# A change to a kernel

A Trainium2 kernel in raw Bass. Each change is traced through the code before it is run; then its result is given, and at the end why.

## The inputs

The reference program's inputs, by name, type and shape:

~~~text
x: float32 [16, 128, 256]
ctx_1024: float32 [16, 128, 256]
mask_1x1xSxS2_if1: int32 [1, 1, 128, 128]
mask_BxSxS2_fk0: float32 [16, 128, 128]
g_xattn: float32 [2]
g_ffn: float32 [2]
L0_xattn_Wq: float32 [256, 256]
L0_xattn_bq: float32 [256]
L0_xattn_Wk: float32 [256, 256]
L0_xattn_bk: float32 [256]
L0_xattn_Wv: float32 [256, 256]
L0_xattn_bv: float32 [256]
L0_xattn_Wo: float32 [256, 256]
L0_xattn_bo: float32 [256]
L0_ffn_Wg: float32 [8, 256, 256]
L0_ffn_Wu: float32 [8, 256, 256]
L0_ffn_Wd: float32 [8, 256, 256]
L0_ffn_Wr: float32 [256, 8]
L0_ffn_temperature: float32 [1]
L1_xattn_Wq: float32 [256, 256]
L1_xattn_bq: float32 [256]
L1_xattn_Wk: float32 [256, 256]
L1_xattn_bk: float32 [256]
L1_xattn_Wv: float32 [256, 256]
L1_xattn_bv: float32 [256]
L1_ffn_wg: float32 [256, 8]
L1_ffn_w1: float32 [8, 256, 1024]
L1_ffn_w2: float32 [8, 1024, 256]
~~~

## The kernel

This version passes the check below. Parts that the changes do not touch are left out, as marked.

~~~python
import math
from contextlib import ExitStack
import numpy as np
import concourse.bass as bass
from concourse import mybir
ALU = mybir.AluOpType
ACT = mybir.ActivationFunctionType
AX = mybir.AxisListType
F32 = mybir.dt.float32
F32R = mybir.dt.float32r
BF16 = mybir.dt.bfloat16
I32 = mybir.dt.int32
P = 128
B, S, D = 16, 128, 256
K2 = D // P
H, DH = 16, 16
T = B * S
GB = 4
G = B // GB
GT = GB * S
UNITS = 2 * GB
E = 8
I0 = 256
W2C = 6 * I0
F1 = 1024
# ... lines 26 to 34 stand in the diff
NEG = -1000000000.0
C_ID, C_TRI, C_ODD, C_IDX, C_REV, C_TOK, C_OWN = 0, 128, 256, 257, 257 + 128, 257 + 256, 257 + 260
C_N = 257 + 264
def constants():
    p = np.arange(P)
# ... lines 40 to 43 left out
    c[:, C_IDX:C_IDX + P] = np.tile(np.arange(E), P // E)
    c[:, C_REV:C_REV + P] = E - np.tile(np.arange(E), P // E)
# ... lines 46 to 48 left out
class Signal:
    def __init__(self, sem, per):
        self.sem, self.per = sem, per
    def credit(self, eng):
        eng.sem_inc(self.sem, self.per)
    def now(self, g, n):
        return g * self.per + (self.per + n)
    def before(self, g, n):
        return g * self.per + n
    def total(self, turns):
        return (turns + 1) * self.per
class Steps(Signal):
    def __init__(self, sem, per):
        super().__init__(sem, per)
        self.last = 0
    def done(self, ins):
        ins.then_inc(self.sem, 1)
        self.last += 1
        return self.last
def block_kernel(nc, x, ctxT, maskf, gx, gf, wa0, bcols, bv0, bo0, w0, wrs, temp, wa1, bv1,
                 w1, w2, const, out, slots, stop_after=4):
    with ExitStack() as ctx:
        def sem(name):
            return ctx.enter_context(nc.semaphore(name))
        def sb(name, cols, dt=F32):
            return ctx.enter_context(nc.sbuf_tensor(name, [P, cols], dt))
        psum = ctx.enter_context(nc.psum_tensor("psum", [P, 8, 512], F32))
        x_all = sb("x_all", B * ROW).rearrange("p (t c) -> p t c", c=ROW)
        cst = sb("cst", C_N)
        ident = cst[:, C_ID:C_ID + P]
        neg_ident = sb("neg_ident", P)
        parity = sb("parity", 2)
        ones_r = sb("ones_r", P, F32R)
        ones_b = sb("ones_b", P, BF16)
        tri_b = sb("tri_b", P, BF16)
        biasc = sb("biasc", 8)
# ... lines 85 to 91 stand in the diff
        w_exp = sb("w_exp", E * B).rearrange("p (e t) -> p e t", e=E)
        w_cur = [sb(f"w_cur{i}", B) for i in range(2)]
        tgate = sb("tgate", 4)
        arena = sb("arena", 36352, F32R)
        at = [0]
        def cut(cols):
            at[0] += cols
            assert at[0] <= 36352
# ... lines 100 to 102 left out
        wa = pair(4 * K2 * D)
        wa = [w.rearrange("p (m k n) -> p m k n", m=4, k=K2) for w in wa]
# ... lines 105 to 107 left out
        wr = [w.rearrange("p (l k n) -> p l k n", l=2, k=K2) for w in pair(2 * K2 * P)]
        mark = at[0]
        cT = [w.rearrange("p (k t) -> p k t", k=K2) for w in pair(K2 * GT)]
        xnT = [w.rearrange("p (k t) -> p k t", k=K2) for w in pair(K2 * GT)]
# ... lines 112 to 119 left out
        xnT_b = [w.rearrange("p (k t) -> p k t", k=K2) for w in pair(K2 * GT)]
# ... lines 121 to 126 left out
        work = sb("work", 9728)
        wat = [0]
        def fcut(cols):
            wat[0] += cols
            assert wat[0] <= 9728, wat
            return work[:, wat[0] - cols:wat[0]]
# ... lines 133 to 139 left out
        o_tok = fcut(D)
        xn = [fcut(D) for _ in range(2)]
        stats = fcut(2 * 6 * GB).rearrange("p (n s) -> p n s", s=6)
        mv = fcut(2 * 2 * GB).rearrange("p (n s) -> p n s", s=2)
        rstd, newton = fcut(2 * GB), fcut(2 * GB)
        mx = [fcut(8) for _ in range(2)]
        rden = fcut(H)
        wat[0] = fmark
        lgT = fcut(T)
        gu_s = [fcut(GT) for _ in range(2)]
        gu_h = [fcut(GT) for _ in range(2)]
        rt = [fcut(P) for _ in range(9)]
        rs = [fcut(B) for _ in range(4)]
        wat[0] = 0
# ... lines 154 to 160 stand in the diff
        wat[0] = fmark
        v1 = fcut(GB * D).rearrange("p (b n) -> p b n", b=GB)
# ... lines 163 to 178 stand in the diff
        xd = [fcut(D) for _ in range(2)]
        yo = [[fcut(D) for j in range(2)] for i in range(2)]
        out_idx = [sb(f"out_idx{i}", 2, I32) for i in range(2)]
        xs = x_all
        ps = psum
# ... lines 184 to 191 stand in the diff
                step(dve.scalar_tensor_tensor(r, u, 1.5, r, ALU.add, ALU.mult))
        def alone(eng):
            eng.sem_inc(s_passed, 1)
        s_const, s_small = sem("const_loaded"), sem("small_loaded")
        s_waraw = sem("attn_weights_loaded")
        s_x, s_c = sem("x_loaded"), sem("ctx_loaded")
        s_setup = Steps(sem("vector_setup_step"), 0)
# ... lines 199 to 229 left out
        vs = Steps(sem("vector_step"), VS1)
# ... lines 231 to 233 left out
        re_step = Steps(sem("routing_step"), 0)
# ... lines 235 to 243 left out
        as2 = Steps(sem("vector_step2"), 3 * NC2)
# ... lines 245 to 247 left out
        c3_hi, c3_lo = signal("ctx3_high", 1), signal("ctx3_low", 1)
        na, nat = signal("xn2_ready", GB), signal("xn2_transposed", GB)
        na_hi, na_lo = signal("xn2T_high", 2), signal("xn2T_low", 2)
        nb, nbt = signal("xn3_ready", GB), signal("xn3_transposed", GB)
        nb_hi, nb_lo = signal("xn3T_high", 2), signal("xn3T_low", 2)
        pk3, pv3, pq3 = signal("k1_projected", 2), signal("v1_projected", 2), signal("q1_projected", 2)
        k1_ok, v1_ok, q1_ok = signal("k1_ready", 2), signal("v1_ready", 2), signal("q1_ready", 2)
        s1 = signal("scores1_ready", 1)
        s1m, m1 = signal("scores1_masked", 1), signal("max1_ready", 1)
# ... lines 257 to 259 left out
        a1 = signal("attn1_ready", 2)
        x3 = signal("x3_ready", GB)
        l1, l1c, l1t = signal("logits1_ready", 1), signal("logits1_copied", 1), signal("logits1_transposed", 1)
        ex1, r1e = signal("gate_shift_ready", 1), signal("gate_exp_ready", 1)
# ... lines 264 to 269 stand in the diff
        xd_ok = signal("slots_normalised", 4)
        xd_t = signal("slots_transposed", 2)
        di_hi, di_lo = signal("slotsT_high", 2), signal("slotsT_low", 2)
        h1, h1_hi, h1_lo = signal("hidden_ready", 16), signal("hidden_high", 16), signal("hidden_low", 16)
# ... lines 274 to 278 left out
        ds4 = Steps(sem("vector_step4"), 2)
        block = ctx.enter_context(nc.Block())
        def two_seqs(t, c):
            return t[:, :, 2 * c * P:(2 * c + 2) * P].rearrange("p k (b t) -> p b k t", b=2)
        def slot_cols(t):
            return t.rearrange("p k (b t) -> p b k t", b=2)
        def in_bank(i):
            return ps[:, i, :].rearrange("p (b k t) -> p b k t", b=2, k=K2)
        @block.sync
        def _(sp):
            sp.dma_start(cst[:, :], const).then_inc(s_const, 16)
            sp.dma_start(x_all[:, 0:GB, 0:D], x[0:GB].rearrange("b s d -> s b d")).then_inc(s_x, 16)
            sp.dma_start(probs_raw := work[:, fmark:fmark + 4 * K2 * D].rearrange("p (m k n) -> p m k n", m=4, k=K2),
                         wa0.rearrange("m (k p) n -> p m k n", p=P)).then_inc(s_waraw, 16)
            sp.dma_start(c_in, ctxT[:, 0:GT].rearrange("(k p) t -> p k t", p=P)).then_inc(s_c, 16)
# ... lines 294 to 303 left out
            with sp.Fori(0, G - 1) as g:
# ... lines 305 to 310 left out
                sp.dma_start(x_all[:, bass.ds(g * GB + GB, GB), 0:D],
                             x[bass.ds(g * GB + GB, GB)].rearrange("b s d -> s b d")).then_inc(s_x, 16)
# ... lines 313 to 315 left out
            with sp.Fori(1, E // 2) as g:
                for i in range(2):
                    sp.wait_ge(w2_lo.sem, w2_lo.before(g, i + 1))
                    alone(sp)
                    sp.dma_start(raw[i], w0[bass.ds(2 * g + i, 1)].rearrange("e p n -> p (e n)")).then_inc(s_raw2[i], 16)
            sp.wait_ge(s_wexp, 1)
            sp.dma_start(wa1_raw, wa1.rearrange("m (k p) n -> p m k n", p=P)).then_inc(s_wa1, 16)
            sp.wait_ge(w2_lo.sem, w2_lo.total(E // 2))
            def loads(g):
                sp.wait_ge(c3_lo.sem, c3_lo.before(g, 1))
                alone(sp)
                sp.wait_ge(c3_hi.sem, c3_hi.before(g, 1))
                alone(sp)
                sp.dma_start(c_in, ctxT[:, bass.ds(g * GT, GT)].rearrange("(k p) t -> p k t", p=P)).then_inc(s_c3, 16)
                sp.wait_ge(s1m.sem, s1m.before(g, 1))
                alone(sp)
                sp.dma_start(mask, maskf[bass.ds(g * GB, GB)].rearrange("b q k -> q b k")).then_inc(s_m3, 16)
            def base_out(g):
                sp.wait_ge(x3.sem, x3.now(g, GB))
                alone(sp)
                sp.dma_start(out[bass.ds(g * GB, GB)].rearrange("b s d -> s b d"), x_all[:, bass.ds(g * GB, GB), 0:D]
                             ).then_inc(s_base, 16)
            loads(0)
            with sp.Fori(0, G - 1) as g:
                loads(g + 1)
                base_out(g)
            base_out(G - 1)
            sp.wait_ge(s_disp, 16 * B + 16)
            sp.wait_ge(s_base, 16 * (1 + G))
            def load4(i, e):
                sp.dma_start(raw4[i][:, 0, :].rearrange("p (k n) -> p k n", k=K2),
                             w1[e].rearrange("e (k p) n -> p (e k) n", p=P)).then_inc(s_raw4[i], 16)
                sp.dma_start(raw4[i][:, 1, :].rearrange("p (f n) -> p f n", f=8),
                             w2[e].rearrange("e (f p) n -> p (e f) n", p=P)).then_inc(s_raw4[i], 16)
            load4(0, slice(0, 1))
            sp.dma_start(xs[:, :, :], slots[0:T, :].rearrange("(t p) c -> p t c", p=P)).then_inc(s_xs, 16)
            load4(1, slice(1, 2))
            with sp.Fori(0, E // 2 - 1) as g:
                for i in range(2):
                    sp.wait_ge(w4_hi.sem, w4_hi.now(g, 2 * i + 2))
                    alone(sp)
                    sp.wait_ge(w4_l1.sem, w4_l1.now(g, i + 1))
                    alone(sp)
                    sp.wait_ge(w4_l2.sem, w4_l2.now(g, i + 1))
                    alone(sp)
                    load4(i, bass.ds(2 * g + 2 + i, 1))
        @block.scalar
        def _(act):
# ... lines 364 to 367 left out
            act.activation(wa[0][:, :, :, :], wraw, ACT.Copy).then_inc(s_wa_hi, 1)
            act.wait_ge(s_small, 16 * 8)
            act.activation(tgate[:, :], scal[:, 0:4], ACT.Tanh).then_inc(s_tanh, 1)
            act.wait_ge(s_wa_lo, 1)
            with act.Fori(0, G) as g:
# ... lines 373 to 375 left out
                act.activation(cT[0], c_in, ACT.Copy).then_inc(c_hi.sem, 1)
# ... lines 377 to 418 left out
            for n in range(G):
                act.wait_ge(lg, n + 1)
                act.activation(lgT[0:E, n * GT:(n + 1) * GT], ps[0:E, n, :], ACT.Copy).then_inc(lgc, 1)
            act.wait_ge(s_inh, 1)
            act.activation(rt[2], rt[1], ACT.Exp, scale=-1.0).then_inc(s_inh, 1)
            act.wait_ge(s_fb, 1)
            act.activation(rt[4], rt[3], ACT.Exp, scale=-1.0 / 0.1).then_inc(s_fb, 1)
            act.wait_ge(s_fb, 2)
            act.activation(rt[5], rt[3], ACT.Exp, scale=-1.0 / 0.3).then_inc(s_fb, 1)
            for s in (sl, hh):
                s.credit(act)
            with act.Fori(0, E // 2) as g:
                def high(i):
# ... lines 432 to 434 left out
                    act.activation(hT[c % 2][0][:, i % 2, :], gu_h[i % 2], ACT.Copy).then_inc(hh.sem, 1)
# ... lines 436 to 442 left out
            act.wait_ge(dn.sem, dn.total(E // 2))
            for s in (c3_hi, na_hi, nb_hi, k1_ok, q1_ok, e1, p1_ok, l1c, r1e):
                s.credit(act)
            def turn3(ga, gb):
                if ga is not None:
                    act.wait_ge(s_c3, ga * 16 + 16)
                    act.wait_ge(pv3.sem, pv3.before(ga, 2))
                    act.activation(cT[0], c_in, ACT.Copy).then_inc(c3_hi.sem, 1)
                if gb is not None:
                    act.wait_ge(t1.sem, t1.now(gb, 1))
                    act.wait_ge(a1.sem, a1.before(gb, 2))
                    act.activation(p1T, ps[:, 4, :].rearrange("p (b q) -> p b q", b=GB), ACT.Copy).then_inc(p1_ok.sem, 1)
                if ga is not None:
                    for m in range(2):
# ... lines 457 to 478 stand in the diff
                    for b in range(GB):
                        act.activation(sc1[:, b, :], sc1[:, b, :], ACT.Exp, bias=nmax[:, b:b + 1], accum_out=sum1[:, b:b + 1]
# ... lines 481 to 487 stand in the diff
            turn3(None, G - 1)
            for s in (w4_hi, di_hi, h1_hi):
                s.credit(act)
            def split(g, i, a):
                act.wait_ge(s_raw4[i], 32 * g + 32)
                act.wait_ge(d4.sem, d4.before(g, i + 1))
                act.activation(w4[i][0][:, a, :], raw4[i][:, a, :], ACT.Copy).then_inc(w4_hi.sem, 1)
            def slots_high(g, i):
                act.wait_ge(xd_t.sem, xd_t.now(g, i + 1))
                act.wait_ge(h1.sem, h1.before(g, 8 * i + 8))
                act.activation(slot_cols(diT[i][0]), in_bank(6 + i), ACT.Copy).then_inc(di_hi.sem, 1)
            def hidden(g, i, f):
# ... lines 500 to 502 left out
                act.activation(h4[i][0][:, f, :], ps[:, f % 4, 0:CAP], ACT.Relu).then_inc(h1_hi.sem, 1)
# ... lines 504 to 513 left out
            act.wait_ge(a1.sem, a1.total(G))
            act.wait_ge(l1.sem, l1.total(G))
# ... lines 516 to 522 left out
        def _(dve):
# ... lines 524 to 560 left out
                def x_of(b):
                    return x_all[:, bass.ds(g * GB + b, 1), 0:D].rearrange("p a d -> p (a d)")
                def step(ins):
                    vs.done(ins)
                    own()
# ... lines 566 to 570 left out
                def normalise(n, b, dst, sig):
                    dve.tensor_scalar(dst, x_of(b), mv[:, n, 0:1], rstd[:, n:n + 1], ALU.subtract, ALU.mult
                                      ).then_inc(sig.sem, 1)
# ... lines 574 to 661 left out
            def seq(ins):
                dve.wait_ge(re_step.sem, re_step.done(ins))
# ... lines 664 to 700 left out
            with dve.Fori(0, E // 2) as g:
# ... lines 702 to 707 left out
                def low(i):
                    dve.wait_ge(hh.sem, hh.now(g, i + 1))
                    dve.tensor_tensor(hT[i // 2 % 2][1][:, i % 2, :], gu_h[i % 2], hT[i // 2 % 2][0][:, i % 2, :],
                                      ALU.subtract).then_inc(hl.sem, 1)
                def accumulate(c):
# ... lines 713 to 720 left out
                    if as2.last:
                        dve.wait_ge(as2.sem, as2.now(g, as2.last))
                    for j in range(4):
                        t = 4 * n + j
                        ins = dve.scalar_tensor_tensor(x_all[:, t, 0:D], ps[:, 4 + 2 * (c % 2) + j // 2, (j % 2) * D:(j % 2 + 1) * D],
                                                       w_cur[e][:, t:t + 1], x_all[:, t, 0:D], ALU.mult, ALU.add)
                        if j < 3:
                            as2.done(ins)
                        else:
                            ins.then_inc(ac.sem, 1)
# ... lines 731 to 735 left out
                        low(i - 1)
                    if i >= 4 and i % 2 == 0:
                        accumulate(i // 2 - 2)
                low(NH2 - 1)
# ... lines 740 to 777 stand in the diff
                    seqb(dve.tensor_scalar(gsc, gsc, tgate[:, 1:2], None, ALU.mult))
                    for b in range(GB):
# ... lines 780 to 786 stand in the diff
                        dve.tensor_tensor(v1[:, 2 * c:2 * c + 2, :], ps[:, 2 + c, :].rearrange("p (b n) -> p b n", b=2),
# ... lines 788 to 813 stand in the diff
                    dve.scalar_tensor_tensor(sc1, mask, NEG, ps[:, 4, :].rearrange("p (b k) -> p b k", b=GB), ALU.mult, ALU.add
                                             ).then_inc(s1m.sem, 1)
                    dve.wait_ge(s1m.sem, s1m.now(ga, 1))
# ... lines 817 to 858 stand in the diff
            turn3(None, G - 1)
            for s in (xd_ok, di_lo, w4_l2, h1_lo, y4, ds4, idx4):
                s.credit(dve)
            def slots_norm(g, i):
                for j in range(2):
                    row = xs[:, bass.ds(4 * g + 2 * i + j, 1), :].rearrange("p a c -> p (a c)") if not isinstance(g, int) \
                        else xs[:, 4 * g + 2 * i + j, :]
                    dve.wait_ge(xd_t.sem, xd_t.now(g, 1) if i else xd_t.before(g, 2))
                    dve.tensor_scalar(xd[j], row[:, 0:D], row[:, D:D + 1], row[:, D + 1:D + 2], ALU.mult, ALU.add
                                      ).then_inc(xd_ok.sem, 1)
            def slots_low(g, i):
                dve.wait_ge(di_hi.sem, di_hi.now(g, i + 1))
                dve.tensor_tensor(slot_cols(diT[i][1]), in_bank(6 + i), slot_cols(diT[i][0]), ALU.subtract
                                  ).then_inc(di_lo.sem, 1)
            def split_w2(g, i):
                dve.wait_ge(w4_hi.sem, w4_hi.now(g, 2 * i + 2))
                dve.tensor_tensor(w4[i][1][:, 1, :], raw4[i][:, 1, :], w4[i][0][:, 1, :], ALU.subtract).then_inc(w4_l2.sem, 1)
# ... lines 876 to 879 left out
            def rows_out(g, i):
# ... lines 881 to 883 left out
                sel = slice(t, t + 2) if isinstance(g, int) else bass.ds(t, 2)
                dve.tensor_copy(out_idx[i][:, :].rearrange("p (a o) -> p a o", o=1), xs[:, sel, D + 3:D + 4]).then_inc(idx4.sem, 1)
                for j in range(2):
                    row = xs[:, t + j, :] if isinstance(g, int) else xs[:, bass.ds(t + j, 1), :].rearrange("p a c -> p (a c)")
                    ins = dve.scalar_tensor_tensor(yo[i][j], ps[:, 4 + i, j * D:(j + 1) * D], row[:, D + 2:D + 3],
                                                   row[:, 0:D], ALU.mult, ALU.add)
                    ins.then_inc(y4.sem if j else ds4.sem, 1)
# ... lines 891 to 911 left out
        def _(pe):
# ... lines 913 to 915 left out
            def product(dst, left, right, last_of=None):
                n = 0
                for k in range(K2):
                    for i, j in THREE:
                        mm = pe.matmul(dst, left(i, k), right(j, k), start=(n == 0), stop=(n == 3 * K2 - 1))
                        n += 1
                return mm
# ... lines 923 to 1058 left out
            for t in range(B):
                mm = pe.transpose(ps[:, 4, t * E:(t + 1) * E], lgT[0:E, t * P:(t + 1) * P], ident[0:E, 0:E])
            mm.then_inc(lgt, 1)
# ... lines 1062 to 1064 left out
            with pe.Fori(0, E // 2) as g:
                def gate_up(i):
# ... lines 1067 to 1070 left out
                    for bank, at0, prior, done in ((0, 0, sl, gt), (2, 2 * I0, hm, up)):
                        pe.wait_ge(prior.sem, prior.now(g, i - 1) if i >= 2 else prior.before(g, NH2 - 1 + i))
                        product(ps[:, bank + i % 2, :],
                                lambda a, k: w2s[e][a][:, at0 + k * I0 + m * P:at0 + k * I0 + (m + 1) * P],
                                lambda b, k: xnT_all[b][:, k, n * GT:(n + 1) * GT]).then_inc(done.sem, 1)
                def down(c):
# ... lines 1077 to 1080 left out
                    for j in range(4):
                        mm = product(ps[:, 4 + 2 * (c % 2) + j // 2, (j % 2) * D:(j % 2 + 1) * D],
                                     lambda a, k: hT[c % 2][a][:, k, j * P:(j + 1) * P],
                                     lambda b, k: w2s[e][b][:, 4 * I0 + k * D:4 * I0 + (k + 1) * D])
                    mm.then_inc(dn.sem, 1)
# ... lines 1086 to 1091 left out
            for s in (nat, nbt, pk3, pv3, pq3, s1, t1, a1, l1, l1t, loc1):
                s.credit(pe)
            pe.wait_ge(ac.sem, ac.total(E // 2))
            pe.wait_ge(s_wa1_lo, 1)
            def turn3(ga, gb):
                def transposes3(g, b, xn3, bank, sig, done):
# ... lines 1098 to 1118 stand in the diff
                    pe.wait_ge(nb_hi.sem, nb_hi.before(gb, 2))
                    pe.wait_ge(nb_lo.sem, nb_lo.before(gb, 2))
                    for b in range(GB):
                        mm = pe.matmul(ps[:, 6 + b // 2, (b % 2) * D:(b % 2 + 1) * D], p1T[:, b, :], v1[:, b, :], start=True, stop=True)
# ... lines 1123 to 1128 stand in the diff
                            b = 2 * c + i
# ... lines 1130 to 1144 stand in the diff
                        for k in range(2):
                            mm = pe.matmul(ps[:, 4, b * P:(b + 1) * P], q1[:, k, b * P:(b + 1) * P], k1[:, k, b * P:(b + 1) * P],
# ... lines 1147 to 1167 stand in the diff
            turn3(None, G - 1)
            for s in (xd_t, h1, d4):
                s.credit(pe)
            def slots_transposed(g, i):
                pe.wait_ge(xd_ok.sem, xd_ok.now(g, 2 * i + 2))
                pe.wait_ge(di_lo.sem, di_lo.before(g, i + 1))
                for j in range(2):
                    for k in range(K2):
                        mm = pe.transpose(ps[:, 6 + i, j * 256 + k * P:j * 256 + (k + 1) * P], xd[j][:, k * P:(k + 1) * P], ident)
                mm.then_inc(xd_t.sem, 1)
# ... lines 1178 to 1187 left out
            def down4(g, i):
# ... lines 1189 to 1191 left out
                for j in range(2):
                    for f in range(8):
                        if j == 0:
                            pe.wait_ge(h1_lo.sem, h1_lo.now(g, 8 * i + f + 1))
                        for n, (a, b) in enumerate(THREE):
                            mm = pe.matmul(ps[:, 4 + i, j * D:(j + 1) * D], h4[i][a][:, f, j * P:(j + 1) * P],
                                           w4[i][b][:, 1, f * D:(f + 1) * D], start=(f == 0 and n == 0), stop=(f == 7 and n == 2))
                mm.then_inc(d4.sem, 1)
# ... lines 1200 to 1308 left out
    rows = np.arange(D).reshape(2, 4, 2, DH).transpose(1, 0, 2, 3).reshape(-1)
# ... lines 1310 to 1336 left out
~~~

## The check

Each version is built for the chip and then run in the instruction-level simulator with its race detector on. The run must end, and the outputs must be finite and agree with the reference within bounds. A version can fail by a data race, a semaphore race, a deadlock, NaN or inf, wrong values, a read of memory that it has not written, or a refusal by the build. The simulator fills memory that was never written with NaN and refuses most reads of bytes that still belong to an earlier tile. The race detector takes semaphore waits and drains, with what follows from them, as order. Queue order serves between TensorE's matmuls and transposes, except in the row-tile case below; on another engine it does not order a compute instruction's write after an earlier compute instruction's read, whatever the distance. It also counts as data races, when nothing orders them, two engines on one PSUM bank and 32-partition quadrant, reads included; two matmuls from different row tiles of one tiling mode into one bank and quadrant; and two Pool instructions in which different Q7 cores both read or both write the same 16 partitions, the cores being counted from each operand's start partition. A wait on an engine's compute instruction covers its earlier compute instructions. Most reads of SBUF or PSUM bytes last written under another tensor's name are refused, padding included.

## Change 1, to the kernel above

~~~diff
--- before.py
+++ after.py
@@ -26,9 +26,9 @@
 CAP = T // E
 ROW = D + 4
 EPS = 1e-5
-RSQ = 12
+RSQ = 11
 VS1 = 2 * GB + RSQ + (2 + RSQ) * GB + GB
-DSA, DSB = 21, 48
+DSA, DSB = 9, 29
 GOLD = 1.0 / math.e
 GOLD_LO = 0.5 - math.log(4.0 / 3.0)
 Z_LO = math.log(GOLD_LO / (1.0 - GOLD_LO))
@@ -85,7 +85,7 @@
         biasr = sb("biasr", 3 * D)
         bv0r, bo0r, bv1r = (biasr[:, i * D:(i + 1) * D] for i in range(3))
         scal = sb("scal", 8)
-        scratch = sb("scratch", GB)
+        scratch = sb("scratch", 2 * GB)
         wr_raw = sb("wr_raw", 2 * K2 * E).rearrange("p (l k n) -> p l k n", l=2, k=K2)
         fill = sb("fill", ROW)
         bq1s = sb("bq1s", 2)
@@ -154,7 +154,6 @@
         k1 = fcut(2 * GT).rearrange("p (m t) -> p m t", m=2)
         q1 = fcut(2 * GT).rearrange("p (m t) -> p m t", m=2)
         mask = fcut(GT).rearrange("p (b k) -> p b k", b=GB)
-        xn_a = [fcut(D) for _ in range(2)]
         assert wat[0] <= 2 * W2C
         wat[0] = fmark
         wa1_raw = fcut(3 * K2 * D).rearrange("p (m k n) -> p m k n", m=3, k=K2)
@@ -163,16 +162,17 @@
         sc1 = fcut(GT).rearrange("p (b k) -> p b k", b=GB)
         p1T = fcut(GT).rearrange("p (b q) -> p b q", b=GB)
         lg1T = fcut(GT)
-        r3 = [fcut(GB * E).rearrange("p (b e) -> p b e", b=GB) for _ in range(6)]
+        r3 = [fcut(GB * E).rearrange("p (b e) -> p b e", b=GB) for _ in range(4)]
         r3s = [fcut(GB) for _ in range(6)]
-        xn_b = [fcut(D) for _ in range(2)]
+        counted = fcut(E)
+        xn_a, xn_b = [fcut(D) for _ in range(GB)], [fcut(D) for _ in range(GB)]
         st3 = fcut(2 * 6 * GB).rearrange("p (n s) -> p n s", s=6)
         mv3 = fcut(2 * 2 * GB).rearrange("p (n s) -> p n s", s=2)
         rstd3, newton3 = fcut(2 * GB), fcut(2 * GB)
         nmax, sum1, gsc = fcut(GB), fcut(GB), fcut(GB)
         tok_idx = sb("tok_idx", B, I32)
-        ones_before = sb("ones_before", E)
-        oh_b = sb("oh_b", 2 * GB * E, BF16).rearrange("p (a b e) -> p a b e", a=2, b=GB)
+        ones_before = sb("ones_before", E, BF16)
+        oh_b = sb("oh_b", GB * E, BF16).rearrange("p (b e) -> p b e", b=GB)
         tokn = sb("tokn", 2 * GB)
         wat[0] = 0
         raw4 = [fcut(4096).rearrange("p (a n) -> p a n", a=2) for _ in range(2)]
@@ -184,8 +184,7 @@
         s_passed = sem("wait_passed")
         def reciprocal_root(dve, step, var, r, t):
             step(dve.tensor_scalar(t, var, EPS, None, ALU.add))
-            step(dve.tensor_scalar(r.bitcast(I32), t.bitcast(I32), 1, None, ALU.logical_shift_right))
-            step(dve.tensor_scalar(r.bitcast(I32), r.bitcast(I32), -1.0, float(0x5f3759df), ALU.mult, ALU.add))
+            step(dve.tensor_scalar(r.bitcast(I32), t.bitcast(I32), -0.5, float(0x5f3759df), ALU.mult, ALU.add))
             for _ in range(3):
                 step(dve.tensor_tensor(u := scratch[:, 0:r.shape[1]], r, r, ALU.mult))
                 step(dve.scalar_tensor_tensor(u, u, -0.5, t, ALU.mult, ALU.mult))
@@ -264,6 +263,7 @@
         oh1, loc1 = signal("onehot_ready", 1), signal("places_ready", 1)
         dest = signal("rows_ready", 1)
         dsa, dsb = Steps(sem("vector_step3a"), DSA), Steps(sem("vector_step3b"), DSB)
+        dsr = Steps(sem("vector_root_step3"), RSQ)
         s_xs = sem("slots_loaded")
         s_raw4 = [sem(f"expert1_weights_loaded{i}") for i in range(2)]
         w4_hi, w4_l1, w4_l2 = signal("expert1_high", 4), signal("expert1_w1_low", 2), signal("expert1_w2_low", 2)
@@ -457,22 +457,25 @@
                         act.wait_ge(pk3.sem, pk3.now(ga, m + 1))
                         act.wait_ge(s1.sem, s1.before(ga, 1))
                         act.activation(k1[:, m, :], ps[:, m, :], ACT.Identity, bias=biasc[:, 6 + m:7 + m]).then_inc(k1_ok.sem, 1)
-                    for c in range(2):
-                        act.wait_ge(nat.sem, nat.now(ga, 2 * c + 2))
-                        act.wait_ge(pq3.sem, pq3.before(ga, 2))
-                        act.activation(two_seqs(xnT[0], c), in_bank(c), ACT.Copy).then_inc(na_hi.sem, 1)
-                    for m in range(2):
-                        act.wait_ge(pq3.sem, pq3.now(ga, m + 1))
-                        act.activation(q1[:, m, :], ps[:, 2 + m, :], ACT.Identity, bias=bq1s[:, m:m + 1], scale=1.0 / 16
-                                       ).then_inc(q1_ok.sem, 1)
                 if gb is not None:
                     for c in range(2):
                         act.wait_ge(nbt.sem, nbt.now(gb, 2 * c + 2))
                         act.wait_ge(l1.sem, l1.before(gb, 1))
                         act.activation(two_seqs(xnT_b[0], c), in_bank(6 + c), ACT.Copy).then_inc(nb_hi.sem, 1)
+                if ga is not None:
+                    for c in range(2):
+                        act.wait_ge(nat.sem, nat.now(ga, 2 * c + 2))
+                        act.wait_ge(pq3.sem, pq3.before(ga, 2))
+                        act.activation(two_seqs(xnT[0], c), in_bank(c), ACT.Copy).then_inc(na_hi.sem, 1)
+                if gb is not None:
                     act.wait_ge(l1.sem, l1.now(gb, 1))
                     act.wait_ge(l1t.sem, l1t.before(gb, 1))
                     act.activation(lg1T[0:E, :], ps[0:E, 5, :], ACT.Copy).then_inc(l1c.sem, 1)
+                if ga is not None:
+                    for m in range(2):
+                        act.wait_ge(pq3.sem, pq3.now(ga, m + 1))
+                        act.activation(q1[:, m, :], ps[:, 2 + m, :], ACT.Identity, bias=bq1s[:, m:m + 1], scale=1.0 / 16
+                                       ).then_inc(q1_ok.sem, 1)
                 if ga is not None:
                     act.wait_ge(m1.sem, m1.now(ga, 1))
                     act.wait_ge(x3.sem, x3.before(ga, GB))
@@ -481,7 +484,7 @@
                                        ).then_inc(e1.sem, 1)
                 if gb is not None:
                     act.wait_ge(ex1.sem, ex1.now(gb, 1))
-                    act.activation(r3[5], r3[4], ACT.Exp).then_inc(r1e.sem, 1)
+                    act.activation(r3[3], r3[2], ACT.Exp).then_inc(r1e.sem, 1)
             turn3(0, None)
             with act.Fori(0, G - 1) as g:
                 turn3(g + 1, g)
@@ -740,38 +743,38 @@
                 accumulate(NC2 - 2)
                 accumulate(NC2 - 1)
                 assert as2.last == as2.per
-            for s in (na, nb, na_lo, nb_lo, v1_ok, s1m, m1, x3, ex1, oh1, dest, dsa, dsb):
+            for s in (na, nb, na_lo, nb_lo, v1_ok, s1m, m1, x3, ex1, oh1, dest, dsa, dsb, dsr):
                 s.credit(dve)
             dve.wait_ge(as2.sem, as2.total(E // 2))
             dve.wait_ge(ac.sem, ac.total(E // 2))
             def turn3(ga, gb):
-                dsa.last = dsb.last = 0
+                dsa.last = dsb.last = dsr.last = 0
                 def seqa(ins):
                     dve.wait_ge(dsa.sem, dsa.now(ga, dsa.done(ins)))
                 def seqb(ins):
                     dve.wait_ge(dsb.sem, dsb.now(gb, dsb.done(ins)))
+                def seqr(ins):
+                    dve.wait_ge(dsr.sem, dsr.now(ga if ga is not None else G, dsr.done(ins)))
                 def x_of(g, b):
                     return x_all[:, bass.ds(g * GB + b, 1), 0:D].rearrange("p a d -> p (a d)")
-                def moments(seq, n, src):
-                    alone(dve)
-                    seq(dve.bn_stats(st3[:, n, :], src))
-                    alone(dve)
-                    seq(dve.bn_aggr(mv3[:, n, :], st3[:, n, :]))
-                def root3(seq, half):
-                    sel = slice(half * GB, (half + 1) * GB)
-                    reciprocal_root(dve, seq, mv3[:, sel, 1:2].rearrange("p n o -> p (n o)"), rstd3[:, sel], newton3[:, sel])
-                def normalise(g, n, src, xn3, turned, sig):
-                    b = n % GB
-                    dve.wait_ge(turned.sem, turned.now(g, b - 1) if b >= 2 else turned.before(g, GB - 1 + b))
-                    dve.tensor_scalar(xn3[b % 2], src, mv3[:, n, 0:1], rstd3[:, n:n + 1], ALU.subtract, ALU.mult
+                def moments(steps, g, half, rows):
+                    for b in range(GB):
+                        alone(dve)
+                        steps.done(dve.bn_stats(st3[:, half * GB + b, :], rows(b)))
+                    dve.wait_ge(steps.sem, steps.now(g, steps.last))
+                    for b in range(GB):
+                        alone(dve)
+                        steps.done(dve.bn_aggr(mv3[:, half * GB + b, :], st3[:, half * GB + b, :]))
+                    dve.wait_ge(steps.sem, steps.now(g, steps.last))
+                def normalise(g, b, half, xn3, turned, sig):
+                    n = half * GB + b
+                    if b == 0:
+                        dve.wait_ge(turned.sem, turned.before(g, GB))
+                    dve.tensor_scalar(xn3[b], x_of(g, b), mv3[:, n, 0:1], rstd3[:, n:n + 1], ALU.subtract, ALU.mult
                                       ).then_inc(sig.sem, 1)
                 if ga is not None:
                     dve.wait_ge(na.sem, na.before(ga, GB))
-                    for b in range(GB):
-                        moments(seqa, b, x_of(ga, b))
-                    root3(seqa, 0)
-                    for b in range(GB):
-                        normalise(ga, b, x_of(ga, b), xn_a, nat, na)
+                    moments(dsa, ga, 0, lambda b: x_of(ga, b))
                 if gb is not None:
                     dve.wait_ge(e1.sem, e1.now(gb, GB))
                     seqb(dve.reciprocal(gsc, sum1))
@@ -780,7 +783,16 @@
                         dve.wait_ge(a1.sem, a1.now(gb, b // 2 + 1))
                         dve.scalar_tensor_tensor(x_of(gb, b), ps[:, 6 + b // 2, (b % 2) * D:(b % 2 + 1) * D], gsc[:, b:b + 1],
                                                  x_of(gb, b), ALU.mult, ALU.add).then_inc(x3.sem, 1)
+                    dve.wait_ge(x3.sem, x3.now(gb, GB))
+                    moments(dsb, gb, 1, lambda b: x_of(gb, b))
+                sel = slice(0 if ga is not None else GB, 2 * GB if gb is not None else GB)
+                reciprocal_root(dve, seqr, mv3[:, sel, 1:2].rearrange("p n o -> p (n o)"), rstd3[:, sel], newton3[:, sel])
+                if gb is not None:
+                    for b in range(GB):
+                        normalise(gb, b, 1, xn_b, nbt, nb)
                 if ga is not None:
+                    for b in range(GB):
+                        normalise(ga, b, 0, xn_a, nat, na)
                     for c in range(2):
                         dve.wait_ge(pv3.sem, pv3.now(ga, c + 1))
                         dve.wait_ge(a1.sem, a1.before(ga, 2))
@@ -788,26 +800,20 @@
                                           bv1r.rearrange("p (o n) -> p o n", o=1).to_broadcast([P, 2, D]), ALU.add
                                           ).then_inc(v1_ok.sem, 1)
                 if gb is not None:
-                    for b in range(GB):
-                        dve.wait_ge(x3.sem, x3.now(gb, b + 1))
-                        moments(seqb, GB + b, x_of(gb, b))
+                    seqb(dve.tensor_copy(x_all[:, bass.ds(gb * GB, GB), D:D + 1], rstd3[:, GB:2 * GB].rearrange("p (b o) -> p b o", o=1)))
+                    seqb(dve.scalar_tensor_tensor(x_all[:, bass.ds(gb * GB, GB), D + 1:D + 2], mv3[:, GB:2 * GB, 0:1], -1.0,
+                                                  rstd3[:, GB:2 * GB].rearrange("p (b o) -> p b o", o=1), ALU.mult, ALU.mult))
+                    seqb(dve.tensor_copy(x_all[:, bass.ds(gb * GB, GB), D + 3:D + 4], tokn[:, 0:GB].rearrange("p (b o) -> p b o", o=1)))
+                    for c in range(2):
+                        dve.wait_ge(nb_hi.sem, nb_hi.now(gb, c + 1))
+                        dve.tensor_tensor(two_seqs(xnT_b[1], c), in_bank(6 + c), two_seqs(xnT_b[0], c), ALU.subtract
+                                          ).then_inc(nb_lo.sem, 1)
                 if ga is not None:
                     for c in range(2):
                         dve.wait_ge(na_hi.sem, na_hi.now(ga, c + 1))
                         dve.tensor_tensor(two_seqs(xnT[1], c), in_bank(c), two_seqs(xnT[0], c), ALU.subtract
                                           ).then_inc(na_lo.sem, 1)
-                if gb is not None:
-                    root3(seqb, 1)
-                    for b in range(GB):
-                        normalise(gb, GB + b, x_of(gb, b), xn_b, nbt, nb)
-                    seqb(dve.tensor_copy(x_all[:, bass.ds(gb * GB, GB), D:D + 1], rstd3[:, GB:2 * GB].rearrange("p (b o) -> p b o", o=1)))
-                    seqb(dve.scalar_tensor_tensor(x_all[:, bass.ds(gb * GB, GB), D + 1:D + 2], mv3[:, GB:2 * GB, 0:1], -1.0,
-                                                  rstd3[:, GB:2 * GB].rearrange("p (b o) -> p b o", o=1), ALU.mult, ALU.mult))
-                    for c in range(2):
-                        dve.wait_ge(nb_hi.sem, nb_hi.now(gb, c + 1))
-                        dve.tensor_tensor(two_seqs(xnT_b[1], c), in_bank(6 + c), two_seqs(xnT_b[0], c), ALU.subtract
-                                          ).then_inc(nb_lo.sem, 1)
-                if ga is not None:
+                def mask_and_max():
                     dve.wait_ge(s1.sem, s1.now(ga, 1))
                     dve.wait_ge(s_m3, 16 * ga + 16)
                     dve.wait_ge(t1.sem, t1.before(ga, 1))
@@ -817,42 +823,45 @@
                     dve.wait_ge(e1.sem, e1.before(ga, GB))
                     seqa(dve.tensor_reduce(nmax, sc1, AX.X, ALU.max))
                     dve.tensor_scalar(nmax, nmax, -1.0, None, ALU.mult).then_inc(m1.sem, 1)
+                lp = ps[:, 5, 0:GB * E].rearrange("p (b e) -> p b e", e=E)
+                top, rank, gate, row, place, own = (r3s[i] for i in range(6))
+                def over8(col):
+                    return col.rearrange("p (t o) -> p t o", o=1).to_broadcast([P, GB, E])
+                def pick_expert():
+                    dve.wait_ge(l1t.sem, l1t.now(gb, 1))
+                    seqb(dve.tensor_reduce(top, lp, AX.X, ALU.max))
+                    seqb(dve.tensor_tensor(r3[0], lp, over8(top), ALU.is_equal))
+                    seqb(dve.tensor_tensor(r3[0], r3[0], cst[:, C_REV:C_REV + GB * E].rearrange("p (b e) -> p b e", e=E), ALU.mult))
+                    seqb(dve.tensor_reduce(rank, r3[0], AX.X, ALU.max))
+                    dve.wait_ge(loc1.sem, loc1.before(gb, 1))
+                    dve.tensor_tensor(r3[2], lp, over8(top), ALU.subtract).then_inc(ex1.sem, 1)
+                    dve.wait_ge(ex1.sem, ex1.now(gb, 1))
+                    dve.tensor_tensor(oh_b[:, :, :], r3[0], over8(rank), ALU.is_equal).then_inc(oh1.sem, 1)
+                def pick_place():
+                    dve.wait_ge(oh1.sem, oh1.now(gb, 1))
+                    seqb(dve.tensor_reduce(counted[:, :], oh_b[:, :, :].rearrange("p b e -> p e b"), AX.X, ALU.add))
+                    seqb(dve.tensor_scalar(own, tokn[:, GB:2 * GB], -1.0, float(E * CAP), ALU.mult, ALU.add))
+                    seqb(dve.scalar_tensor_tensor(row, rank, -float(CAP), own, ALU.mult, ALU.add))
+                    dve.wait_ge(r1e.sem, r1e.now(gb, 1))
+                    seqb(dve.tensor_reduce(gate, r3[3], AX.X, ALU.add))
+                    seqb(dve.reciprocal(gate, gate))
+                    seqb(dve.tensor_scalar(x_all[:, bass.ds(gb * GB, GB), D + 2:D + 3], gate.rearrange("p (b o) -> p b o", o=1),
+                                           tgate[:, 3:4], None, ALU.mult))
+                    dve.wait_ge(loc1.sem, loc1.now(gb, 1))
+                    seqb(dve.tensor_tensor(r3[1], ps[:, 5, GB * E:2 * GB * E].rearrange("p (b e) -> p b e", e=E), oh_b[:, :, :], ALU.mult))
+                    seqb(dve.tensor_reduce(place, r3[1], AX.X, ALU.add))
+                    seqb(dve.tensor_tensor(row, row, place, ALU.add))
+                    seqb(dve.scalar_tensor_tensor(row, place, float(CAP), row, ALU.is_lt, ALU.mult))
+                    dve.tensor_tensor(tok_idx[:, bass.ds(gb * GB, GB)], row, tokn[:, GB:2 * GB], ALU.add).then_inc(dest.sem, 1)
+                    dve.wait_ge(dest.sem, dest.now(gb, 1))
+                    seqb(dve.tensor_tensor(ones_before[:, :], ones_before[:, :], counted[:, :], ALU.add))
+                    seqb(dve.tensor_scalar(tokn[:, :], tokn[:, :], float(GT), None, ALU.add))
+                if ga is not None:
+                    mask_and_max()
                 if gb is not None:
-                    dve.wait_ge(l1t.sem, l1t.now(gb, 1))
-                    lp = ps[:, 5, 0:GB * E].rearrange("p (b e) -> p b e", e=E)
-                    def over8(col):
-                        return col.rearrange("p (t o) -> p t o", o=1).to_broadcast([P, GB, E])
-                    seqb(dve.tensor_reduce(r3s[0], lp, AX.X, ALU.max))
-                    dve.wait_ge(r1e.sem, r1e.before(gb, 1))
-                    dve.tensor_tensor(r3[4], lp, over8(r3s[0]), ALU.subtract).then_inc(ex1.sem, 1)
-                    seqb(dve.tensor_tensor(r3[0], lp, over8(r3s[0]), ALU.is_equal))
-                    seqb(dve.tensor_tensor(r3[0], r3[0], cst[:, C_REV:C_REV + GB * E].rearrange("p (b e) -> p b e", e=E), ALU.mult))
-                    seqb(dve.tensor_reduce(r3s[1], r3[0], AX.X, ALU.max))
-                    seqb(dve.tensor_tensor(r3[0], r3[0], over8(r3s[1]), ALU.is_equal))
-                    seqb(dve.tensor_copy(r3[1][:, 0, :], ones_before[:, :]))
-                    for b in range(1, GB):
-                        seqb(dve.tensor_tensor(r3[1][:, b, :], r3[1][:, b - 1, :], r3[0][:, b - 1, :], ALU.add))
-                    seqb(dve.tensor_tensor(ones_before[:, :], r3[1][:, GB - 1, :], r3[0][:, GB - 1, :], ALU.add))
-                    dve.wait_ge(loc1.sem, loc1.before(gb, 1))
-                    seqb(dve.tensor_copy(oh_b[:, 0, :, :], r3[0]))
-                    dve.tensor_copy(oh_b[:, 1, :, :], r3[1]).then_inc(oh1.sem, 1)
-                    dve.wait_ge(r1e.sem, r1e.now(gb, 1))
-                    seqb(dve.tensor_reduce(r3s[2], r3[5], AX.X, ALU.add))
-                    seqb(dve.reciprocal(r3s[2], r3s[2]))
-                    seqb(dve.tensor_scalar(x_all[:, bass.ds(gb * GB, GB), D + 2:D + 3], r3s[2].rearrange("p (b o) -> p b o", o=1), tgate[:, 3:4], None, ALU.mult))
-                    seqb(dve.tensor_copy(x_all[:, bass.ds(gb * GB, GB), D + 3:D + 4], tokn[:, 0:GB].rearrange("p (b o) -> p b o", o=1)))
-                    seqb(dve.tensor_tensor(r3[3], r3[0], cst[:, C_IDX:C_IDX + GB * E].rearrange("p (b e) -> p b e", e=E), ALU.mult))
-                    seqb(dve.tensor_reduce(r3s[4], r3[3], AX.X, ALU.add))
-                    dve.wait_ge(loc1.sem, loc1.now(gb, 1))
-                    seqb(dve.tensor_tensor(r3[2], ps[:, 5, GB * E:2 * GB * E].rearrange("p (b e) -> p b e", e=E), r3[0], ALU.mult))
-                    seqb(dve.tensor_reduce(r3s[3], r3[2], AX.X, ALU.add))
-                    seqb(dve.scalar_tensor_tensor(r3s[5], r3s[4], float(CAP), r3s[3], ALU.mult, ALU.add))
-                    seqb(dve.tensor_tensor(r3s[5], r3s[5], tokn[:, GB:2 * GB], ALU.subtract))
-                    seqb(dve.scalar_tensor_tensor(r3s[5], r3s[3], float(CAP), r3s[5], ALU.is_lt, ALU.mult))
-                    seqb(dve.tensor_tensor(r3s[5], r3s[5], tokn[:, GB:2 * GB], ALU.add))
-                    seqb(dve.tensor_scalar(tokn[:, :], tokn[:, :], float(GT), None, ALU.add))
-                    dve.tensor_copy(tok_idx[:, bass.ds(gb * GB, GB)], r3s[5]).then_inc(dest.sem, 1)
-                assert dsa.last in (0, DSA) and dsb.last in (0, DSB), (dsa.last, dsb.last)
+                    pick_expert()
+                    pick_place()
+                assert dsa.last in (0, DSA) and dsb.last in (0, DSB) and dsr.last == RSQ, (dsa.last, dsb.last)
             turn3(0, None)
             with dve.Fori(0, G - 1) as g:
                 turn3(g + 1, g)
@@ -1098,21 +1107,13 @@
                     pe.wait_ge(sig.sem, sig.now(g, b + 1))
                     for k in range(K2):
                         mm = pe.transpose(ps[:, bank + b // 2, (b % 2) * 256 + k * P:(b % 2) * 256 + (k + 1) * P],
-                                          xn3[b % 2][:, k * P:(k + 1) * P], ident)
+                                          xn3[b][:, k * P:(k + 1) * P], ident)
                     mm.then_inc(done.sem, 1)
                 if gb is not None:
                     for b in range(GB):
                         pe.wait_ge(e1.sem, e1.now(gb, b + 1))
                         mm = pe.transpose(ps[:, 4, b * P:(b + 1) * P], sc1[:, b, :], ident)
                     mm.then_inc(t1.sem, 1)
-                if ga is not None:
-                    pe.wait_ge(c3_hi.sem, c3_hi.now(ga, 1))
-                    pe.wait_ge(c3_lo.sem, c3_lo.now(ga, 1))
-                    pe.wait_ge(na_hi.sem, na_hi.before(ga, 2))
-                    pe.wait_ge(na_lo.sem, na_lo.before(ga, 2))
-                    for m in range(2):
-                        product(ps[:, m, :], lambda i, k: wa[i][:, 1, k, m * P:(m + 1) * P], lambda j, k: cT[j][:, k, :]
-                                ).then_inc(pk3.sem, 1)
                 if gb is not None:
                     pe.wait_ge(p1_ok.sem, p1_ok.now(gb, 1))
                     pe.wait_ge(v1_ok.sem, v1_ok.now(gb, 2))
@@ -1123,6 +1124,13 @@
                         if b % 2:
                             mm.then_inc(a1.sem, 1)
                 if ga is not None:
+                    pe.wait_ge(c3_hi.sem, c3_hi.now(ga, 1))
+                    pe.wait_ge(c3_lo.sem, c3_lo.now(ga, 1))
+                    pe.wait_ge(na_hi.sem, na_hi.before(ga, 2))
+                    pe.wait_ge(na_lo.sem, na_lo.before(ga, 2))
+                    for m in range(2):
+                        product(ps[:, m, :], lambda i, k: wa[i][:, 1, k, m * P:(m + 1) * P], lambda j, k: cT[j][:, k, :]
+                                ).then_inc(pk3.sem, 1)
                     pe.wait_ge(q1_ok.sem, q1_ok.before(ga, 2))
                     for c in range(2):
                         for i in range(2):
@@ -1130,15 +1138,32 @@
                             mm = product(ps[:, 2 + c, i * D:(i + 1) * D], lambda i, k: cT[i][:, k, b * P:(b + 1) * P],
                                          lambda j, k: wa[j][:, 2, k, :])
                         mm.then_inc(pv3.sem, 1)
+                if gb is not None:
+                    for b in range(GB):
+                        transposes3(gb, b, xn_b, 6, nb, nbt)
+                if ga is not None:
                     pe.wait_ge(k1_ok.sem, k1_ok.now(ga, 2))
                     for b in range(GB):
                         transposes3(ga, b, xn_a, 0, na, nat)
+                if gb is not None:
+                    pe.wait_ge(nb_hi.sem, nb_hi.now(gb, 2))
+                    pe.wait_ge(nb_lo.sem, nb_lo.now(gb, 2))
+                    pe.wait_ge(dest.sem, dest.before(gb, 1))
+                    product(ps[:, 5, :], lambda i, k: wr[i][:, 1, k, :], lambda j, k: xnT_b[j][:, k, :]).then_inc(l1.sem, 1)
+                if ga is not None:
                     pe.wait_ge(na_hi.sem, na_hi.now(ga, 2))
                     pe.wait_ge(na_lo.sem, na_lo.now(ga, 2))
                     pe.wait_ge(v1_ok.sem, v1_ok.now(ga, 2))
                     for m in range(2):
                         product(ps[:, 2 + m, :], lambda i, k: wa[i][:, 0, k, m * P:(m + 1) * P], lambda j, k: xnT[j][:, k, :]
                                 ).then_inc(pq3.sem, 1)
+                if gb is not None:
+                    pe.wait_ge(l1c.sem, l1c.now(gb, 1))
+                    alone(pe)
+                    for b in range(GB):
+                        mm = pe.transpose(ps[:, 5, b * E:(b + 1) * E], lg1T[0:E, b * P:(b + 1) * P], ident[0:E, 0:E])
+                    mm.then_inc(l1t.sem, 1)
+                if ga is not None:
                     pe.wait_ge(q1_ok.sem, q1_ok.now(ga, 2))
                     pe.wait_ge(p1_ok.sem, p1_ok.before(ga, 1))
                     for b in range(GB):
@@ -1147,21 +1172,14 @@
                                            start=(k == 0), stop=(k == 1))
                     mm.then_inc(s1.sem, 1)
                 if gb is not None:
-                    for b in range(GB):
-                        transposes3(gb, b, xn_b, 6, nb, nbt)
-                    pe.wait_ge(nb_hi.sem, nb_hi.now(gb, 2))
-                    pe.wait_ge(nb_lo.sem, nb_lo.now(gb, 2))
-                    pe.wait_ge(dest.sem, dest.before(gb, 1))
-                    product(ps[:, 5, :], lambda i, k: wr[i][:, 1, k, :], lambda j, k: xnT_b[j][:, k, :]).then_inc(l1.sem, 1)
-                    pe.wait_ge(l1c.sem, l1c.now(gb, 1))
-                    alone(pe)
-                    for b in range(GB):
-                        mm = pe.transpose(ps[:, 5, b * E:(b + 1) * E], lg1T[0:E, b * P:(b + 1) * P], ident[0:E, 0:E])
-                    mm.then_inc(l1t.sem, 1)
                     pe.wait_ge(oh1.sem, oh1.now(gb, 1))
-                    pe.matmul(ps[:, 5, GB * E:2 * GB * E], tri_b[:, :], oh_b[:, 0, :, :], start=True, stop=False)
-                    pe.matmul(ps[:, 5, GB * E:2 * GB * E], ones_b[:, :], oh_b[:, 1, :, :], start=False, stop=True
-                              ).then_inc(loc1.sem, 1)
+                    place = ps[:, 5, GB * E:2 * GB * E].rearrange("p (b e) -> p b e", e=E)
+                    pe.matmul(place, tri_b[:, :], oh_b[:, :, :], start=True, stop=False)
+                    for b in range(GB - 1):
+                        pe.matmul(place[:, b + 1:GB, :], ones_b[:, :], oh_b[:, b:b + 1, :].to_broadcast([P, GB - 1 - b, E]),
+                                  start=False, stop=False, skip_group_check=True)
+                    pe.matmul(place, ones_b[:, :], ones_before[:, :].rearrange("p (o e) -> p o e", o=1).to_broadcast([P, GB, E]),
+                              start=False, stop=True).then_inc(loc1.sem, 1)
             turn3(0, None)
             with pe.Fori(0, G - 1) as g:
                 turn3(g + 1, g)
~~~

### Trace

1. The hunks in order.
 - Constants: RSQ 11, DSA 9, DSB 29.
 - `scratch` grows to 8 columns.
 - `xn_a` leaves the low part of `work`. The fmark part gets `counted`, four `xn_a`, four `xn_b` and four `r3`. `ones_before` becomes BF16 and `oh_b` loses an axis.
 - `reciprocal_root` merges its shift and multiply.
 - A new semaphore, `dsr`.
 - ScalarE turn: nb copies, na copies, logits, q1, exp; `r3[3]` from `r3[2]`.
 - VectorE turn: batched moments, one shared root, normalise of nb then na, `mask_and_max`, `pick_expert`, `pick_place`.
 - TensorE turn: reordered over banks 0 to 7; places in bank 5 built by prefix matmuls.

2. Step counts. The root issues 1 + 1 + 3·3 = 11, which is RSQ. Turn `a` has 4 `bn_stats`, 4 `bn_aggr` and one reduce: 9. Turn `b` has 2 for `gsc`, 8 moments, 3 columns of `x_all`, 4 in `pick_expert` and 12 in `pick_place`: 29. All match the final assert.

3. Does `dsr` get repeated values? The turns use `ga` = 0, 1, 2, 3 and then `G` = 4. With a credit of 11, turn 0 waits 12 to 22, turn 2 waits 34 to 44 and the last waits 56 to 66. VectorE alone increments and waits, so every value has one meaning. The merged line gives 0x5f3759df minus half the bits; fp32 rounding only perturbs the first guess, and three Newton rounds follow.

4. Space. From fmark the new cuts are 1024 + 512·3 + 128 + 24 + 8 + 1024 + 1024 + 48 + 16 + 16 + 12 = 4860 columns. The phase-two cuts from the same mark are 2048 + 1024 + 1024 + 1152 + 64 = 5312 and fit in 9728, so 4860 fits, and fmark is at most 4416. `xn_a` starts at fmark + 2720, past `wa1_raw` (1536 columns).

5. First writes. The new buffers cover `gu_s`, `gu_h` and `rt`. VectorE waits `as2.total` and `ac.total` first, and `low(NH2 - 1)` waited on the final `hh`, so ScalarE's use of `gu_h` is over. All views belong to the one tensor `work`. `oh_b` is written before TensorE reads it by `oh1`. The initial clearing of `ones_before` is in left-out lines.

6. Can four-deep `xn` buffers be overwritten early? At b = 0, `turned.before(g, GB)` is 4g + 4: the credit of 4 plus all transposes of g turns. For g = 0 the credit suffices; for g = 2 it needs 12, both earlier turns complete. That closes it for both lists.

7. Moments. `bn_aggr` follows a wait on the last `bn_stats`, and the root follows a wait on the last `bn_aggr` of each half. Turn 0 selects 0:4, middle turns 0:8, the last 4:8, so no unwritten half is read. `x_of(gb, b)` is read after `x3.now(gb, GB)`.

8. Does the new engine order cycle? For turn (g+1, g): TensorE does t1, a1, pk3, pv3; VectorE needs e1 and a1, then gives nb and na, then needs pv3. TensorE then transposes nb; ScalarE's k1 needs only pk3 and past scores, and na is transposed after `k1_ok`. ScalarE copies nb, na; VectorE subtracts nb, na; TensorE makes l1, q1, l1t, s1; ScalarE supplies l1c between. VectorE masks on s1, then picks on l1t; `r1e` follows ScalarE's exp on m1. Nothing waits on a later item.

9. PSUM. a1 writes banks 6 and 7 after `nb_hi.before` and `nb_lo.before`. pk3 takes banks 0 and 1 after `na_hi.before` and `na_lo.before`; pv3 takes 2 and 3 after `q1_ok.before`; q1 follows `v1_ok.now`. In bank 5, every read of `lp` precedes `oh1`, which TensorE awaits before the place matmuls, and VectorE reads places after `loc1`. The next l1 waits `dest.before`.

10. Place arithmetic. The first matmul has `start=True` over 32 columns, so later ones accumulate, as the Trainium skill's PSUM page states for matmuls without `first_mm`. Sequence b adds to b+1..3, giving the old prefix; `ones_before` adds the past turns, at most 16 per partition and exact in BF16. `row` = −256·(8 − idx) + 2048 − tokn = 256·idx − tokn, as before.

11. The tail of `pick_place` is where something moved past the signal. `tok_idx` is written with `.then_inc(dest.sem, 1)`, VectorE waits for `dest`, and only then issues `seqb(dve.tensor_tensor(ones_before[:, :], ones_before[:, :], counted[:, :], ALU.add))`. Within turns TensorE's read of `ones_before` is over by `loc1`, and `seqb` covers the next turn. `counted`, however, lies in `work`. Who takes those bytes next?

12. `counted` sits at fmark + 2712 to fmark + 2720, so no higher than column 7136. `raw4` is cut from `wat[0] = 0` as two blocks of 4096, columns 0 to 8191, and covers it whole. SyncE writes it through `load4(0, ...)` and `load4(1, ...)`, with only `sp.wait_ge(s_disp, 16 * B + 16)` and `sp.wait_ge(s_base, 16 * (1 + G))` before.

13. Does either wait cover the read on the last turn, gb = 3? `s_base` comes from `base_out`, gated by `x3`, much earlier in the turn. `s_disp` counts dispatch, which needs `tok_idx` and hence `dest`; `dest` fires before the read is issued. The increment that completes the read is on `dsb`, and no printed line outside VectorE waits on it. Removed code had its final `tensor_copy` carry `dest`, with `ones_before` updated earlier, so `dest` used to cover every use of this area. The dispatch code is left out and unchanged by the diff; a wait there on something past `dest` cannot be ruled out.

14. In time the read will usually finish long before the dispatch DMAs land, so values likely stay right. The DMA write is still unordered with the VectorE read, and elapsed time is not a semaphore.

15. Weighing: counts, space, banks, signal order and arithmetic close. The one open pair is the last turn's VectorE read of `counted` against the SyncE load of `raw4`, both after `dest` with no edge between them. The forecast is a data race on `work` in the race detector, not a hang or wrong values.

Verdict before the run: it fails with a data race (chance of passing: 14 in 100).

### Result

The version failed with a data race.

~~~text
RaceCondition: Single-core race (core 0)
WRITE(work) without proper synchronization with prior op READ(work) which is DVE instruction #1116, but this WRITE is only synchronized with DVE instructions through #1115. The current op is SDMA packets on HWDGE queue of SP (qSPDynamicHW) engines 0,1,2,3,4,5,6,7,8,9,10,11,12,13,14,15 (#43 on engine 0).
Prior Instruction I-2405 : DVE TensorTensor wait:S[rows_ready]>=5 out=[dt.bfloat16@ones_before_set:[[8, 128], [1, 8]]] in=[dt.bfloat16@ones_before_set:[[8, 128], [1, 8]], dt.float32@work_set+6808:[[9728, 128], [1, 8]]] op=AluOpType.add  update:S[vector_step3b]++1
Current Instruction I-201 :  SP DMACopy out=[dt.float32@work_set+6144:[[9728, 128], [256, 8], [1, 256]]] in=[dt.float32@in_w2_set+262144:[[256, 128], [32768, 8], [1, 256]]] queue=qSPDynamicHW mode=Copy oob_is_err=True cce_op=AluOpType.bypass single_packet=False ant_dge_precooked=True  update:S[expert1_weights_loaded1]+=16
~~~

## Trying a fix

Step 13 found this fault. DVE #1115 raises rows_ready; #1116 then reads `counted` at work+6808. SyncE's load of raw4[1][:, 1, :] covers columns 6144 to 8191, ordered only through #1115. The repair places that read before `dest`.

~~~diff
--- before.py
+++ after.py
@@ -853,7 +853,7 @@
                     seqb(dve.tensor_tensor(row, row, place, ALU.add))
                     seqb(dve.scalar_tensor_tensor(row, place, float(CAP), row, ALU.is_lt, ALU.mult))
+                    seqb(dve.tensor_tensor(ones_before[:, :], ones_before[:, :], counted[:, :], ALU.add))
                     dve.tensor_tensor(tok_idx[:, bass.ds(gb * GB, GB)], row, tokn[:, GB:2 * GB], ALU.add).then_inc(dest.sem, 1)
                     dve.wait_ge(dest.sem, dest.now(gb, 1))
-                    seqb(dve.tensor_tensor(ones_before[:, :], ones_before[:, :], counted[:, :], ALU.add))
                     seqb(dve.tensor_scalar(tokn[:, :], tokn[:, :], float(GT), None, ALU.add))
                 if ga is not None:
~~~

The update now completes before `dest` fires, and it still follows `loc1.now`, so TensorE has finished reading `ones_before`. `dsb` stays at 29 steps. The one instruction left after `dest` updates `tokn`, a tensor of its own, and its wait on `dest` remains. The next turn's matmuls see the update through `oh1`. The remaining risk is a fault in the last phase or in the final values, which the stopped run never reached; the arithmetic traced gives little reason to expect one. Chance of passing: 90 in 100.

The patched version passed the check.

The run confirms that the early update orders the `counted` read before SyncE's loads, and the end values pass; it was not run on a chip. For the check the patch cures the fault. It gives up the overlap of the `ones_before` update with what follows `dest`; the rest of the change stays. Giving `counted` its own tensor, instead of a cut of `work`, is another place to mend, not run.

## Why change 1 failed

The deciding rule, from the check's text, is that a wait on an engine's compute instruction covers that instruction and the engine's earlier compute instructions, never a later one. In the passing kernel `dest` came on the turn's last instruction, after the `ones_before` update, so whatever waited on it covered every use of this part of `work`. The Trainium skill's architecture overview calls unsynchronised concurrent access a real hazard. Here, however, no printed line reads `ones_before` after the last turn's add, so a lost race would spoil a dead value; not run.

On a chip. Only the checker objects to this; by the code and the pages no harm to the result on a chip follows (not run).

The trace in hindsight. The forecast was right. Step 13 decided it, after steps 11 and 12 found the address overlap. Recounts agree: 9, 29 and 11 steps; 4860 and 5312 columns; `dsr` values 12 to 22, 34 to 44 and 56 to 66.

Step 12's bound of 7136 holds; the true column is 6808, inside `raw4[1]`. Step 13 left open whether the left-out dispatch code waits on something past `dest`, and the message settles it: synchronisation stops at #1115. Step 14's timing was a guess; the stronger point, which it lacks, is that no printed line uses that sum again. The counts and values that the trace closed also hold in the patched version, which passed the check.

To carry over. When work is moved behind the instruction that carries a completion signal, check whether it reads or writes memory that another engine or a DMA takes over with only that signal as order, on the last turn too. Find a wait that covers the moved work, or keep that work before the signal.
